# Rescheduling of the windowed GNN path: edge-basis preparation beside the table rows, pair building, early second-pass sums, and a split final normalization

A Trainium2 kernel in Tile, reviewed for correctness before it was run.

## The reference

~~~python
import numpy as np
import jax
import jax.numpy as jnp
def _softmax(x, axis=-1):
    return jax.nn.softmax(x, axis=axis)
def _gelu(x):
    return jax.nn.gelu(x, approximate=True)
def _silu(x):
    return jax.nn.silu(x)
def _sigmoid(x):
    return jax.nn.sigmoid(x)
def _layernorm(x, axis=-1, eps=1e-05):
    m = jnp.mean(x, axis=axis, keepdims=True)
    v = jnp.var(x, axis=axis, keepdims=True)
    return (x - m) / jnp.sqrt(v + eps)
def _scatter_add(tgt, idx, src, axis=0):
    return tgt.at[idx].add(src)
def _segment_sum(src, seg, n):
    return jax.ops.segment_sum(src, seg, n)
kernel_name = 'mk_gnn_resnorm_d1_gnn_r8_2b60a8'
def setup_inputs(seed: int=0):
    np.random.seed(seed)
    _w = jnp.asarray
    def _rec_inputs():
        import jax
        import jax.numpy as jnp
        _gk = jax.random.key(seed)
        x = -8.776e-05 + 1 * jax.random.normal(jax.random.fold_in(_gk, 1), (1250, 512), jnp.float32)
        src = jax.random.randint(jax.random.fold_in(_gk, 2), (40000,), 0, 1250, jnp.int32)
        dst = jax.random.randint(jax.random.fold_in(_gk, 3), (40000,), 0, 1250, jnp.int32)
        _o = jnp.argsort(dst, stable=True)
        src = src[_o]
        dst = dst[_o]
        edge_attr_3 = -0.000369394 + 0.57735 * jax.random.normal(jax.random.fold_in(_gk, 11), (40000, 3), jnp.float32)
        edge_weight = jax.random.uniform(jax.random.fold_in(_gk, 13), (40000,), jnp.float32, 0.0, 1.39999)
        return (x, src, dst, edge_attr_3, edge_weight)
    x, src, dst, edge_attr_3, edge_weight = _rec_inputs()
    def _L0_gnn_setup():
        import jax, jax.numpy as jnp
        import numpy as np
        N_NODES = 1250
        N_EDGES = 20000
        R_CUT = 1.4415
        N_RBF = 20
        def silu(x):
            return x * jax.nn.sigmoid(x)
        def _painn_block(x, edge_index, edge_attr1, edge_attr2, W1, b1, W2, b2, W3, b3, U, V, Wu1, bu1, Wu2, bu2):
            src, dst = (edge_index[0], edge_index[1])
            E = src.shape[0]
            x_j = x[src]
            v_j = x_j[:, :384].reshape(E, 128, 3)
            s_j = x_j[:, 384:]
            s_j = silu(s_j @ W1 + b1) @ W3 + b3
            r = edge_attr2[:, None]
            n = jnp.arange(1, N_RBF + 1, dtype=x.dtype)
            rbf = jnp.sqrt(2.0 / R_CUT) * jnp.sin(n * jnp.pi * r / R_CUT) / r
            cutoff = 0.5 * (jnp.cos(jnp.pi * r / R_CUT) + 1.0) * (r < R_CUT)
            edge_basis = rbf * cutoff @ W2 + b2
            split = s_j * edge_basis
            s1, s2, s3 = (split[:, :128], split[:, 128:256], split[:, 256:])
            v_msg = v_j * s1[:, :, None] + s3[:, :, None] * edge_attr1[:, None, :]
            msg = jnp.concatenate([v_msg.reshape(E, 384), s2], axis=1)
            x = x + jax.ops.segment_sum(msg, dst, num_segments=N_NODES)
            x_j = x[src]
            v = x_j[:, :384].reshape(E, 3, 128)
            v = v @ U
            v_V = v @ V
            v = v.reshape(E, 128, 3)
            v_V = v_V.reshape(E, 128, 3)
            norm = jnp.linalg.norm(v_V, axis=2)
            s = x_j[:, 384:]
            h = silu(jnp.concatenate([norm, s], axis=1) @ Wu1 + bu1) @ Wu2 + bu2
            s1, s2, s3 = (h[:, :128], h[:, 128:256], h[:, 256:])
            v = v * s1[:, :, None]
            dot = jnp.einsum('ijk,ijk->ij', v, v_V)
            scal = dot + s3
            msg = jnp.concatenate([v.reshape(E, 384), scal], axis=1)
            x = x + jax.ops.segment_sum(msg, dst, num_segments=N_NODES)
            return x
        key = jax.random.key(seed)
        ks = jax.random.split(key, 12)
        x = jax.random.normal(ks[0], (N_NODES, 512), jnp.float32)
        edge_index = jax.random.randint(ks[1], (2, N_EDGES), 0, N_NODES, dtype=jnp.int64)
        ea1 = jax.random.normal(ks[2], (N_EDGES, 3), jnp.float32)
        edge_attr1 = ea1 / jnp.linalg.norm(ea1, axis=1, keepdims=True)
        edge_attr2 = jax.random.uniform(ks[3], (N_EDGES,), jnp.float32) * 1.3 + 0.1
        def lin(k, fi, fo):
            return (jax.random.normal(k, (fi, fo), jnp.float32) / np.sqrt(fi)).astype(jnp.float32)
        return {'x': x, 'edge_index': edge_index, 'edge_attr1': edge_attr1, 'edge_attr2': edge_attr2, 'W1': lin(ks[4], 128, 128), 'b1': jnp.zeros(128, jnp.float32), 'W2': lin(ks[5], 20, 384), 'b2': jnp.zeros(384, jnp.float32), 'W3': lin(ks[6], 128, 384), 'b3': jnp.zeros(384, jnp.float32), 'U': lin(ks[7], 128, 128), 'V': lin(ks[8], 128, 128), 'Wu1': lin(ks[9], 256, 128), 'bu1': jnp.zeros(128, jnp.float32), 'Wu2': lin(ks[10], 128, 384), 'bu2': jnp.zeros(384, jnp.float32)}
    _L0_gnn_all = _L0_gnn_setup()
    _L0_gnn_in = {k: v for k, v in _L0_gnn_all.items() if k in ('W1', 'b1', 'W2', 'b2', 'W3', 'b3', 'U', 'V', 'Wu1', 'bu1', 'Wu2', 'bu2')}
    del _L0_gnn_all
    return {'x': x, 'src': src, 'dst': dst, 'edge_attr_3': edge_attr_3, 'edge_weight': edge_weight, 'L0_gnn_W1': _L0_gnn_in['W1'], 'L0_gnn_b1': _L0_gnn_in['b1'], 'L0_gnn_W2': _L0_gnn_in['W2'], 'L0_gnn_b2': _L0_gnn_in['b2'], 'L0_gnn_W3': _L0_gnn_in['W3'], 'L0_gnn_b3': _L0_gnn_in['b3'], 'L0_gnn_U': _L0_gnn_in['U'], 'L0_gnn_V': _L0_gnn_in['V'], 'L0_gnn_Wu1': _L0_gnn_in['Wu1'], 'L0_gnn_bu1': _L0_gnn_in['bu1'], 'L0_gnn_Wu2': _L0_gnn_in['Wu2'], 'L0_gnn_bu2': _L0_gnn_in['bu2']}
def reference(x, src, dst, edge_attr_3, edge_weight, L0_gnn_W1, L0_gnn_b1, L0_gnn_W2, L0_gnn_b2, L0_gnn_W3, L0_gnn_b3, L0_gnn_U, L0_gnn_V, L0_gnn_Wu1, L0_gnn_bu1, L0_gnn_Wu2, L0_gnn_bu2):
    import jax
    import jax.numpy as jnp
    def _L0_gnn_ref(x, edge_index, edge_attr1, edge_attr2, W1, b1, W2, b2, W3, b3, U, V, Wu1, bu1, Wu2, bu2):
        import jax, jax.numpy as jnp
        import numpy as np
        N_NODES = 1250
        N_EDGES = 20000
        R_CUT = 1.4415
        N_RBF = 20
        def silu(x):
            return x * jax.nn.sigmoid(x)
        def _painn_block(x, edge_index, edge_attr1, edge_attr2, W1, b1, W2, b2, W3, b3, U, V, Wu1, bu1, Wu2, bu2):
            src, dst = (edge_index[0], edge_index[1])
            E = src.shape[0]
            x_j = x[src]
            v_j = x_j[:, :384].reshape(E, 128, 3)
            s_j = x_j[:, 384:]
            s_j = silu(s_j @ W1 + b1) @ W3 + b3
            r = edge_attr2[:, None]
            n = jnp.arange(1, N_RBF + 1, dtype=x.dtype)
            rbf = jnp.sqrt(2.0 / R_CUT) * jnp.sin(n * jnp.pi * r / R_CUT) / r
            cutoff = 0.5 * (jnp.cos(jnp.pi * r / R_CUT) + 1.0) * (r < R_CUT)
            edge_basis = rbf * cutoff @ W2 + b2
            split = s_j * edge_basis
            s1, s2, s3 = (split[:, :128], split[:, 128:256], split[:, 256:])
            v_msg = v_j * s1[:, :, None] + s3[:, :, None] * edge_attr1[:, None, :]
            msg = jnp.concatenate([v_msg.reshape(E, 384), s2], axis=1)
            x = x + jax.ops.segment_sum(msg, dst, num_segments=N_NODES)
            x_j = x[src]
            v = x_j[:, :384].reshape(E, 3, 128)
            v = v @ U
            v_V = v @ V
            v = v.reshape(E, 128, 3)
            v_V = v_V.reshape(E, 128, 3)
            norm = jnp.linalg.norm(v_V, axis=2)
            s = x_j[:, 384:]
            h = silu(jnp.concatenate([norm, s], axis=1) @ Wu1 + bu1) @ Wu2 + bu2
            s1, s2, s3 = (h[:, :128], h[:, 128:256], h[:, 256:])
            v = v * s1[:, :, None]
            dot = jnp.einsum('ijk,ijk->ij', v, v_V)
            scal = dot + s3
            msg = jnp.concatenate([v.reshape(E, 384), scal], axis=1)
            x = x + jax.ops.segment_sum(msg, dst, num_segments=N_NODES)
            return x
        return _painn_block(x, edge_index, edge_attr1, edge_attr2, W1, b1, W2, b2, W3, b3, U, V, Wu1, bu1, Wu2, bu2)
    edge_index = jnp.stack([src, dst])
    x = _layernorm(x + _L0_gnn_ref(x, edge_index, edge_attr_3, edge_weight, L0_gnn_W1, L0_gnn_b1, L0_gnn_W2, L0_gnn_b2, L0_gnn_W3, L0_gnn_b3, L0_gnn_U, L0_gnn_V, L0_gnn_Wu1, L0_gnn_bu1, L0_gnn_Wu2, L0_gnn_bu2), axis=-1)
    return x
_drawn_inputs = setup_inputs
def setup_inputs(seed=0):
    import zlib
    import numpy as np
    out = dict(_drawn_inputs(seed))
    spreads = {'L0_gnn_b1': (0.0, 0.1),
     'L0_gnn_b2': (0.0, 0.347),
     'L0_gnn_b3': (0.0, 0.1),
     'L0_gnn_bu1': (0.0, 2.0),
     'L0_gnn_bu2': (0.0, 2.0)}
    factors = {}
    for name, (base, spread) in spreads.items():
        noise = np.random.default_rng([zlib.crc32(name.encode()), seed]).standard_normal(out[name].shape)
        drawn = base * np.exp(spread * noise) if base else spread * noise
        out[name] = jnp.asarray(drawn.astype(out[name].dtype))
    for name, factor in factors.items():
        out[name] = (out[name] * factor).astype(out[name].dtype)
    return out
~~~

## The kernel before

This version passed the check below.

Parts that the change does not touch are left out, as marked.

~~~python
import math
from contextlib import ExitStack
import numpy as np
import concourse.bass as bass
import concourse.tile as tile
from concourse import mybir
from concourse._compat import with_exitstack
F32 = mybir.dt.float32
F16 = mybir.dt.float16
BF16 = mybir.dt.bfloat16
F32R = mybir.dt.float32r
I32 = mybir.dt.int32
AF = mybir.ActivationFunctionType
ALU = mybir.AluOpType
AX = mybir.AxisListType
PSUM = bass.MemoryType.PSUM
P = 128
C = 128
V = 3 * C
R_CUT = 1.4415
N_RBF = 20
EPS = 1e-05
MAGIC = 12582912.0
TWO_PI = float(np.nextafter(np.float32(2.0 * math.pi), np.float32(0.0)))
NORM = 0.5 * math.sqrt(2.0 / R_CUT)
FEAT = 32
BIAS_ROWS = 33
CHUNK = 512
TPC = CHUNK // P
CPG = 4
SHARE = 16
MARGIN = 8
WIN = SHARE + 2 * MARGIN
GSPAN = CPG * SHARE
REACH = GSPAN - SHARE + WIN
KEPT = P - 2 * MARGIN
LOW = 256
PARTS = 5
PACK = 4096.0
REC = 8
GROUP = 4
LEAD = 3
LAG = 2
# ... lines 44 to 69 left out
):
# ... lines 71 to 73 left out
    NB = -(-n_nodes // P)
    tail = n_nodes - (NB - 1) * P
    NCH = -(-n_edges // CHUNK)
    NGR = -(-NCH // CPG)
    NCP = NGR * CPG
# ... lines 79 to 84 left out
    const = ctx.enter_context(tc.tile_pool(name="const", bufs=1))
    fields = ctx.enter_context(tc.tile_pool(name="fields", bufs=1))
    sh.counts = fields.tile([P, NB, NGR * GSPAN + REACH - GSPAN], F16, name="counts")
# ... lines 88 to 92 left out
    front = front_scope.enter_context(tc.tile_pool(name="front", bufs=1))
    ps_front = front_scope.enter_context(tc.tile_pool(name="ps_front", bufs=1, space=PSUM))
# ... lines 95 to 107 left out
    def numbers(shape, pattern, base, step, name):
        t = const.tile(shape, F32, name=name)
# ... lines 110 to 116 left out
    dst_r = front.tile([NCP, CHUNK], I32, name="dst_r")
    nc.gpsimd.memset(dst_r[unfilled:, :], inside)
    load_edges(dst_r, dst)
    sh.store = const.tile([P, NB * width * 3 // 2], F32, name="store")
    sh.xt = sh.store[:, : NB * width].rearrange("p (b f) -> p b f", f=width)
    last = n_nodes + MARGIN - (NB - 1) * P
    warm = const.tile([P, 1], F32, name="warm")
# ... lines 124 to 133 left out
    diff = front.tile([P, P], I32)
# ... lines 135 to 141 left out
    def load(engine, ap, shape, name):
        t = const.tile(shape, F32, name=name)
# ... lines 144 to 151 left out
    bias_f = front.tile([BIAS_ROWS, V + 2 * C], F32, name="bias_f")
# ... lines 153 to 164 left out
    w2_sb = const.tile([P, V], F32)
# ... lines 166 to 179 left out
    ident = const.tile([P, P], F32)
    nc.vector.tensor_scalar(ident, diff, 0.0, None, op0=ALU.is_equal)
    share = front.tile([NCP, 1], F32)
# ... lines 183 to 185 left out
    ones = const.tile([P, P], F32)
    nc.vector.memset(ones, 1.0)
    sh.ones_r = const.tile([BIAS_ROWS, P], F32R, name="ones_r")
# ... lines 189 to 191 left out
    row_i = front.tile([P, 1], I32)
    nc.vector.tensor_copy(row_i, part)
    nc.vector.tensor_scalar(row_i, row_i, -WIN, None, op0=ALU.bitwise_and)
    place = front.tile([P, 3], F32)
# ... lines 196 to 205 left out
    sh.sel = const.tile([P, 2, P], F32, name="sel")
    for k in range(2):
        nc.vector.tensor_scalar(sh.sel[:, k, :], lane, place[:, k : k + 1], None, op0=ALU.is_equal)
    local_r = front.tile([NCP, CHUNK], F32)
    nc.vector.tensor_scalar(local_r, dst_r, share, None, op0=ALU.subtract)
    ends = front.tile([NCP, 2], F32)
    nc.vector.tensor_reduce(ends[:, 0:1], local_r, AX.X, ALU.min)
    nc.vector.tensor_reduce(ends[:, 1:2], local_r, AX.X, ALU.max)
    misses = front.tile([NCP, 1], F32)
# ... lines 215 to 218 left out
    missed_i = fields.tile([1, 1], I32)
    missed = ps_front.tile([1, 1], F32)
    nc.tensor.matmul(missed, misses, ones[:NCP, 0:1], start=True, stop=True)
    nc.vector.tensor_copy(missed_i, missed)
    sh.local = fields.tile([P, NGR, TPC * CPG], F32, name="local")
    sh.weight = fields.tile([P, NGR, TPC * CPG], F32, name="weight")
    sh.attr = fields.tile([P, NGR, TPC * CPG, 3], F32, name="attr")
    sh.src_i = fields.tile([P, NGR, TPC * CPG], I32, name="src_i")
    sh.src_f = fields.tile([P, NGR, TPC * CPG], F32, name="src_f")
    def by_tile(ps, t, col, per, to):
        tp = ps.tile([P, TPC, P], F32, name="tp", bufs=2)
# ... lines 230 to 237 left out
    def turn_s(b0, n):
        tp = ps_front.tile([P, 4 * P], F32, name="xs", bufs=2)
        for b in range(n):
            nc.tensor.transpose(tp[:, b * P : (b + 1) * P], sh.xt[:, b0 + b, V:], ident)
        s_t = front.tile([C, 4 * P], F32, name="s_t", bufs=3)
        nc.vector.tensor_copy(s_t[:, : n * P], tp[:, : n * P])
        s_ts.append(s_t)
    def inner_layer(s_t, b0, n):
        hp = ps_front.tile([C, 4 * P], F32, name="hp", bufs=2)
# ... lines 247 to 259 left out
    sh.bias = const.tile([BIAS_ROWS, V + 2 * C], F32R, name="bias")
# ... lines 261 to 269 left out
    with in_windows.Else():
        general(tc, sh)
def places(sh, b):
    low = MARGIN if b == 0 else 0
    return low, min(P, sh.n_nodes + MARGIN - b * P), b * P - MARGIN + low
def by_sixteen(n):
    whole = n // 16 * 16
    return [(first, end) for first, end in ((0, whole), (whole, n)) if end > first]
# ... lines 278 to 288 left out
def turns(nc, rbf, r, half_n, n):
    ratio = rbf.tile([P, n], F32, name="ratio")
    nc.vector.tensor_scalar(ratio, r, 1.0 / R_CUT, 1.0, op0=ALU.mult, op1=ALU.min)
    turn = rbf.tile([P, n, N_RBF + 1], F32, name="turn")
# ... lines 293 to 298 left out
    whole = rbf.tile([P, n, N_RBF + 1], F32, name="whole")
# ... lines 300 to 302 left out
def waves(nc, rbf, turn, n):
    wave = rbf.tile([P, n, N_RBF + 1], F32, name="wave")
    nc.scalar.activation(wave, turn, AF.Sin, scale=TWO_PI)
    return wave
def damp(nc, rbf, r, wave, basis, n):
    inv = rbf.tile([P, n], F32, name="inv")
    nc.vector.reciprocal(inv, r)
    nc.vector.scalar_tensor_tensor(inv, r, R_CUT, inv, op0=ALU.is_lt, op1=ALU.mult)
    cut = rbf.tile([P, n], F32, name="cut")
# ... lines 312 to 318 left out
def second_table(tc, sh):
    nc = tc.nc
    NB, width, x1, ident = sh.NB, sh.width, sh.x1, sh.ident
    with tc.tile_pool(name="upd1", bufs=1) as one, tc.tile_pool(
        name="upd2", bufs=1
    ) as two, tc.tile_pool(name="ps_upd", bufs=1, space=PSUM) as ps_upd:
        vu = one.tile([P, NB, V], F32)
        vv = one.tile([P, NB, V], F32)
        s_t = one.tile([C, NB, P], F32)
        length = one.tile([P, NB, C], F32)
        for b in range(NB):
            tp = ps_upd.tile([P, 4, P], F32, name="tp", bufs=2)
            for i in range(4):
                nc.tensor.transpose(tp[:, i, :], x1[:, b, i * C : (i + 1) * C], ident)
            x_t = two.tile([P, 3, P], F32)
            nc.vector.tensor_copy(x_t, tp[:, :3, :])
            nc.scalar.copy(s_t[:, b, :], tp[:, 3, :])
            vu_p = ps_upd.tile([P, 3, C], F32)
            vut_p = ps_upd.tile([C, 3, P], F32)
# ... lines 338 to 344 left out
            vu_t = two.tile([C, 3, P], F32)
            nc.vector.tensor_copy(vu_t, vut_p)
            vv_p = ps_upd.tile([P, 3, C], F32)
# ... lines 348 to 351 left out
            square = two.tile([P, V], F32)
# ... lines 353 to 357 left out
        for b in range(NB):
            np_ = ps_upd.tile([P, P], F32, name="tp", bufs=2)
            nc.tensor.transpose(np_, length[:, b, :], ident)
            n_t = two.tile([C, P], F32)
            nc.vector.tensor_copy(n_t, np_)
            hp = ps_upd.tile([C, P], F32)
            nc.tensor.matmul(hp, sh.wu1_sb[:, 0, :], n_t, start=True, stop=False)
            nc.tensor.matmul(hp, sh.wu1_sb[:, 1, :], s_t[:, b, :], start=False, stop=True)
            h_t = two.tile([C, P], F32)
            nc.scalar.activation(h_t, hp, AF.Silu, bias=sh.bu1_sb)
            sp = ps_upd.tile([P, 2, C], F32)
# ... lines 369 to 372 left out
            s13 = two.tile([P, 2, C], F32)
            nc.vector.tensor_add(s13, sp, sh.bu2_sb)
            row = two.tile([P, width], F32)
# ... lines 376 to 380 left out
            prod = two.tile([P, V], F32)
            nc.vector.tensor_mul(prod, row[:, :V], vv[:, b, :])
            dot = two.tile([P, C], F32)
# ... lines 384 to 388 left out
def normalize(tc, sh, pool, row, y, low, high, node):
    nc = tc.nc
    stats = pool.tile([P, 6], F32, name="stats")
    nc.vector.bn_stats(stats, row)
    moments = pool.tile([P, 2], F32, name="moments")
    nc.vector.bn_aggr(moments, stats)
    scale = pool.tile([P, 1], F32, name="scale")
# ... lines 396 to 403 left out
def first_table(tc, sh):
    nc = tc.nc
    NB = sh.NB
    with tc.tile_pool(name="node1", bufs=1) as one, tc.tile_pool(
        name="node2", bufs=2
    ) as two, tc.tile_pool(name="ps_node", bufs=2, space=PSUM) as ps_node:
        s_t = one.tile([C, NB * P], F32)
        h_t = one.tile([C, NB * P], F32)
        for b0 in range(0, NB, 4):
            n = min(4, NB - b0)
            cols = slice(b0 * P, (b0 + n) * P)
            tp = ps_node.tile([P, 4 * P], F32)
# ... lines 416 to 418 left out
            hp = ps_node.tile([C, 4 * P], F32)
            nc.tensor.matmul(hp[:, : n * P], sh.w1_sb, s_t[:, cols], start=True, stop=True)
            nc.scalar.activation(h_t[:, cols], hp[:, : n * P], AF.Silu, bias=sh.b1_sb)
        for b in range(NB):
            pp = ps_node.tile([P, V], F32)
            nc.tensor.matmul(pp, sh.ones[0:1, :], sh.b3_sb, start=True, stop=False)
            nc.tensor.matmul(pp, h_t[:, b * P : (b + 1) * P], sh.w3_sb, start=False, stop=True)
            table_row(nc, sh, pp, b, two.tile([P, V + 2 * C], F32, name="row"))
def table_row(nc, sh, pp, b, row):
    nc.scalar.copy(row[:, V:], pp[:, C:])
    nc.vector.tensor_mul(
# ... lines 430 to 434 left out
def windowed(tc, sh):
# ... lines 436 to 439 left out
    NP = NB * P
    BANK = 512
    EPG = TPC * CPG
    ROWS = 4
    assert NP == PARTS * LOW and P == 2 * GSPAN and WIN == 2 * SHARE and NGR == 2 * NB
    assert LOW == 2 * P and PARTS * REACH <= BANK and sh.n_nodes + MARGIN <= NP
    def lanes(g, i, j):
        c = g * CPG + j
        if c >= NCH:
            return 0
        n = CHUNK if c < NCH - 1 else last_rows
        return max(0, min(P, n - i * P))
    batches = [(g, i) for g in range(NGR) for i in range(TPC) if lanes(g, i, 0)]
    NT = len(batches)
    def tiles(g, i):
        return [j for j in range(CPG) if lanes(g, i, j)]
    def runs(g, i):
        out = []
        for j in tiles(g, i):
            if out and lanes(g, i, out[-1][-1]) == lanes(g, i, j):
                out[-1].append(j)
            else:
                out.append([j])
        return [(slice(js[0], js[-1] + 1), len(js), lanes(g, i, js[0])) for js in out]
    def group_rows(g):
        return max(j + 1 for j in range(CPG) if lanes(g, 0, j)) * WIN
# ... lines 466 to 475 left out
    with tc.tile_pool(name="msg", bufs=4) as pool, tc.tile_pool(
        name="rbf", bufs=1
    ) as rbf, tc.manual_schedule(), ExitStack() as banks:
        number = pool.tile([P, LOW], F16, name="number", bufs=1)
# ... lines 480 to 483 left out
        turn = pool.tile([P, 2, N_RBF, EPG], F32, name="turn", bufs=1)
        NE = NGR * EPG
        every = sh.weight.rearrange("p g t -> p (g t)")
        inv = pool.tile([P, V], F32, name="vv", bufs=1)[:, :NE]
        ratio = pool.tile([P, NE], F32, name="ratio", bufs=1)
        quarter = pool.tile([P, 1], F32, name="quarter", bufs=1)
        fade = pool.tile([P, NE], F32, name="fade", bufs=1)
        src_f = sh.src_f.rearrange("p g t -> p (g t)")
        low = pool.tile([P, NE], F32, name="low", bufs=1)
        worth, less = every, src_f
        magic = pool.tile([P, 2], F32, name="magic", bufs=1)
        column = pool.tile([P, NE, 2], F16, name="column", bufs=1)
        part = pool.tile([P, V], F32, name="square", bufs=1)[:, :NE]
        def ratios():
            nc.vector.tensor_scalar(ratio, every, 1.0 / R_CUT, 1.0, op0=ALU.mult, op1=ALU.min)
            nc.vector.memset(quarter, 0.25 * TWO_PI)
            nc.scalar.activation(fade, ratio, AF.Sin, bias=quarter, scale=-0.5 * TWO_PI)
        def fades(part):
            if part == 0:
                nc.vector.reciprocal(inv, every)
                return
            nc.vector.scalar_tensor_tensor(inv, every, R_CUT, inv, op0=ALU.is_lt, op1=ALU.mult)
            nc.vector.tensor_scalar(fade, fade, NORM, NORM, op0=ALU.mult, op1=ALU.add)
            nc.vector.tensor_mul(fade, fade, inv)
        def floors(to, size):
            nc.vector.tensor_scalar(
                to, src_f, 1.0 / size, -0.5 + 0.5 / size, op0=ALU.mult, op1=ALU.add
            )
            nc.vector.tensor_scalar(to, to, MAGIC, MAGIC, op0=ALU.add, op1=ALU.subtract)
        def split_sources(step):
            if step == 0:
                floors(part, LOW)
                nc.vector.scalar_tensor_tensor(
                    column, part[:, :, None].to_broadcast([P, NE, 2]), float(WIN),
                    sh.local.rearrange("p g t -> p (g t)")[:, :, None].to_broadcast([P, NE, 2]),
                    op0=ALU.mult, op1=ALU.add,
                )
                return
            floors(worth, P)
            nc.vector.scalar_tensor_tensor(
                low, worth, float(P), src_f, op0=ALU.mult, op1=ALU.subtract
            )
            nc.vector.scalar_tensor_tensor(
                worth, part, -2.0, worth, op0=ALU.mult, op1=ALU.add
            )
            nc.vector.tensor_scalar(worth, worth, PACK - 1.0, 1.0, op0=ALU.mult, op1=ALU.add)
            nc.vector.tensor_scalar(less, worth, -1.0, None, op0=ALU.mult)
            for k in range(2):
                nc.vector.memset(magic[:, k : k + 1], (MAGIC, -MAGIC)[k])
        sums = {1: pool.tile([P, width], F32, name="sums_1", bufs=2)}
        nc.gpsimd.memset(sums[1][P - WIN :, :], 0.0)
        def work():
            return ps_work.tile([P, BANK], F32, name="work")
        rows_of, msgs, onehots, turned, hots, spread = {}, {}, {}, {}, {}, {}
        aggs, adjs, ebs, pairs = {}, {}, {}, {}
        def gather(t):
            g, i = batches[t]
            rows_t = pool.tile([P, CPG, V + 2 * C], F32, name="rows_t", bufs=ROWS)
# ... lines 542 to 552 left out
        def make_turns(g, n, part):
            shape = [P, n, N_RBF, EPG]
            args = turn[:, :n].rearrange("p g n t -> p (g n t)")
            if part == 0:
                share = ratio[:, g * EPG : (g + n) * EPG].rearrange("p (g t) -> p g t", t=EPG)
                nc.vector.tensor_mul(
# ... lines 559 to 561 left out
            elif part == 1:
                wholes[g] = rbf.tile([P, 2 * N_RBF * EPG], F32, name="whole")[:, : n * N_RBF * EPG]
                nc.vector.tensor_scalar(
                    wholes[g], args, MAGIC, MAGIC, op0=ALU.add, op1=ALU.subtract
                )
            else:
                nc.vector.tensor_sub(args, args, wholes.pop(g))
                nc.scalar.activation(args, args, AF.Sin, scale=TWO_PI)
        wholes = {}
        basis = pool.tile([P, EPG, FEAT], F32, name="basis", bufs=1)
        nc.gpsimd.memset(basis[:, :, N_RBF:], 0.0)
        nc.gpsimd.memset(basis[:, :, N_RBF], 1.0)
        def make_basis(g):
            nc.vector.tensor_mul(
                basis[:, :, :N_RBF],
                turn[:, (g + 1) % 2 if g else 0].rearrange("p n t -> p t n"),
                fade[:, g * EPG : (g + 1) * EPG, None].to_broadcast([P, EPG, N_RBF]),
            )
        def turn_basis(g):
# ... lines 581 to 586 left out
            turned[g] = pool.tile([P, TPC, P], F32, name="basis_t", bufs=2)
            nc.scalar.copy(turned[g].rearrange("p i e -> p (i e)"), tp)
        def make_hot(g):
            hot = pool.tile([P, EPG, WIN], F32, name="hot", bufs=2)
# ... lines 591 to 597 left out
        def make_spread(g, half):
            if half == 0:
                spread[g] = pool.tile([P, EPG, 3, WIN], F32, name="spread", bufs=2)
# ... lines 601 to 607 left out
        def mark_sources(t):
            g, i = batches[t]
            one = pool.tile([P, CPG, P], F16, name="one", bufs=3)
            for j in tiles(g, i):
                e = g * EPG + i * CPG + j
                nc.scalar.activation(one[:, j, :], number[:, :P], AF.Abs, bias=low[:, e : e + 1])
            for j in tiles(g, i):
                e = g * EPG + i * CPG + j
                nc.scalar.activation(
                    one[:, j, :], one[:, j, :], AF.Relu,
                    scale=less[:, e : e + 1], bias=worth[:, e : e + 1],
                )
            onehots[t] = one
        def edge_factors(t):
            g, i = batches[t]
            eb = ps_work.tile([P, CPG, BANK], F32, name="eb")
# ... lines 624 to 630 left out
        def messages(t):
            g, i = batches[t]
            eb, rows_t = ebs.pop(t), rows_of.pop(t)
            msg = pool.tile([P, CPG, V + 2 * C], F32, name="msg", bufs=2)
            for js, n, m in runs(g, i):
                nc.vector.tensor_mul(msg[:m, js, V:], rows_t[:m, js, V:], eb[:m, js, C:V])
                nc.vector.tensor_mul(
                    msg[:m, js, :V].rearrange("p t (k c) -> p t k c", k=3),
                    rows_t[:m, js, :V].rearrange("p t (k c) -> p t k c", k=3),
                    eb[:m, js, None, :C].to_broadcast([m, n, 3, C]),
                )
            msgs[t] = msg
        def make_pair(t):
            g, i = batches[t]
            pair = pool.tile([P, CPG, PARTS * WIN], F16, name="pair", bufs=2)
            for js, n, m in runs(g, i):
                e = g * EPG + i * CPG + js.start
                shape = [m, n, PARTS * WIN // 2, 2]
                nc.vector.tensor_tensor(
                    pair[:m, js, :].rearrange("p t (l h) -> p t l h", h=2),
                    number[:m, : PARTS * WIN].rearrange("p (l h) -> p l h", h=2)[
                        :, None
# ... lines 653 to 657 left out
        def add_messages(t):
            g, i = batches[t]
            if i == 0:
                aggs[g] = ps_sum.tile([P, width], F32, name="agg")
            agg, msg, js = aggs[g], msgs.pop(t), tiles(g, i)
            for j in js:
                m = lanes(g, i, j)
                nc.tensor.matmul(
# ... lines 666 to 668 left out
            for c in range(3):
                for j in js:
                    m = lanes(g, i, j)
                    nc.tensor.matmul(
                        agg[j * WIN : (j + 1) * WIN, c * C : (c + 1) * C],
                        spread[g][:m, i * CPG + j, c, :], msg[:m, j, width:],
                        start=False, stop=(i == last_tile(g, j) and c == 2),
                        skip_group_check=True,
                    )
        def count_links(t):
            g, i = batches[t]
            if i == 0:
                adjs[g] = ps_sum.tile([P, BANK], F32, name="adj")
            adj, one, pair, js = adjs[g], onehots.pop(t), pairs.pop(t), tiles(g, i)
            to = adj[:, : PARTS * REACH].rearrange("s (p n) -> s p n", n=REACH)
            for j in js:
                m = lanes(g, i, j)
                at = j * SHARE
                nc.tensor.matmul(
                    to[:, :, at : at + WIN], one[:m, j, :],
                    pair[:m, j, :].rearrange("e (p n) -> e p n", n=WIN),
                    start=(i == 0 and j == js[0]), stop=(i == last_tile(g, j)),
                    skip_group_check=True,
                )
        def close_group(g):
            agg, rows = aggs.pop(g), group_rows(g)
            if g % 2 == 0:
                assert rows == P
                sums[g] = pool.tile([P, width], F32, name="sums_0", bufs=1)
                nc.scalar.copy(sums[g], agg)
            else:
                if g + 2 < NGR:
                    assert rows == P
                    sums[g + 2] = pool.tile([P, width], F32, name="sums_1", bufs=2)
# ... lines 703 to 709 left out
            high = pool.tile([P, PARTS, REACH], F32, name="high", bufs=1)[:, :, : reach(g)]
            nc.scalar.activation(high, adj, AF.Identity, scale=1.0 / PACK, bias=magic[:, 0:1])
            both = pool.tile([P, 2, PARTS, REACH], F16, name="both", bufs=1)[:, :, :, : reach(g)]
# ... lines 713 to 741 left out
        def take_block(b):
            blk, xb = blks.pop(b), sh.xt[:, b, :]
            x1 = pool.tile([P, width], F32, name="x1", bufs=2)
# ... lines 745 to 754 left out
        def turn_nodes(b):
# ... lines 756 to 760 left out
            x_t = pool.tile([P, 4, P], F32, name="x_t", bufs=1)
            nc.scalar.copy(x_t.rearrange("p i n -> p (i n)"), tp)
            upd[b] = [x_t]
        def times_u(b):
# ... lines 765 to 770 left out
            vu = pool.tile([P, V], F32, name="vu", bufs=1)
            nc.scalar.copy(vu, vu_p[:, :V])
            upd[b].append(vu)
        def times_uv(b):
# ... lines 775 to 780 left out
            square = pool.tile([P, V], F32, name="square", bufs=1)
            nc.scalar.activation(square, vv_p[:, :V], AF.Square)
            vv = pool.tile([P, V], F32, name="vv", bufs=1)
# ... lines 784 to 795 left out
        def root(b):
            tp = upd[b].pop()
            n_t = pool.tile([C, P], F32, name="n_t", bufs=1)
# ... lines 799 to 806 left out
        def curve(b):
            vu, vv, hp = upd[b]
            h_t = pool.tile([C, P], F32, name="h_t", bufs=1)
# ... lines 810 to 815 left out
        def factors(b):
# ... lines 817 to 819 left out
            s1 = pool.tile([P, C], F32, name="s1", bufs=1)
            nc.scalar.copy(s1, sp[:, :C])
            upd[b].append(s1)
        def scale_row(b):
# ... lines 824 to 830 left out
            prod = pool.tile([P, V], F32, name="square", bufs=1)
# ... lines 832 to 847 left out
        ACCS = 1 + 2 + CPG
        def accumulator(b):
            if b == ACCS + 1:
                return work()
            if b in (0, ACCS):
                return ps_sum.tile([P, width], F32, name="agg")
            if b in (1, ACCS + 2):
                return ps_sum.tile([P, BANK], F32, name="adj")
            if b == 2:
                return ps_sum.tile([P, BANK], F32, name="begun")
            if b == 3:
                held["eb"] = ps_work.tile([P, CPG, BANK], F32, name="eb")
            return held["eb"][:, b - 3, :]
        def five_rows(name, bufs):
            to = pool.tile([P, CPG, V + 2 * C], F32, name=name, bufs=bufs)
# ... lines 863 to 865 left out
        def load_x(first):
            n = min(5, NB - first)
            to = five_rows("rows_t", ROWS)
            if first == 0:
                nc.gpsimd.memset(to[:MARGIN, 0, :], 0.0)
            cols = slice(0, width)
            for b in range(first, first + n):
# ... lines 873 to 878 left out
        def load_rest(first):
# ... lines 880 to 882 left out
            for k in range(n):
                b = first + k
                rows = places(sh, b)[1]
                rest[b] = to[:, k, :]
                nc.gpsimd.tensor_add(rest[b][:rows], rest[b][:rows], kept.pop(b)[:rows])
                if b in partial:
                    nc.gpsimd.tensor_add(rest[b], rest[b], partial.pop(b))
        def products(acc, b, first, end, start, stop):
            for a in range(first, end):
                for k in range(3):
                    nc.tensor.matmul(
                        acc, counts[:, a, b * P : (b + 1) * P], table2(a, k),
                        start=(start and a == first and k == 0),
                        stop=(stop and a == end - 1 and k == 2),
                    )
        begun, partial = {}, {}
        def begin_out(b, a, last, kept):
            if a == 0:
                accs[b] = ps_sum.tile([P, BANK], F32, name="begun")
            products(accs[b], b, a, a + 1, a == 0, last and not kept)
            if last and not kept:
                partial[b] = pool.tile([P, width], F32, name=f"begun_{b}", bufs=1)
                nc.scalar.copy(partial[b], accs.pop(b))
        def add_out(b, first, end):
            new = b not in accs
            if new:
                accs[b] = accumulator(b)
            products(accs[b], b, first, end, new, end == NB)
        def end_out(b):
            row = rest.pop(b)
            nc.vector.tensor_add(row, row, accs.pop(b))
            normalize(tc, sh, pool, row, row, *places(sh, b))
        last_step = {}
        for t, (g, _) in enumerate(batches):
            last_step[g] = t
        first, early, late, dve = {}, {}, {}, {}
        def at(when, step, fn, *args):
            when.setdefault(step, []).append((fn, args))
        def pair_turns(g, part, t):
            n = min(2, NGR - g)
            if n > 0:
                at(dve, t, make_turns, g, n, part)
        for k in range(3):
            pair_turns(1, k, 0)
        for g in range(NGR):
            at(early, last_step[g] + 1, close_group, g)
            at(dve, last_step[g] + 1, add_counts, g)
        for t, (g, i) in enumerate(batches):
            if t + 1 < NT:
                at(early, t, mark_sources, t + 1)
            if g + 1 < NGR:
                if g % 2:
                    if i == 0:
                        at(dve, t, make_hot, g + 1)
                        at(early, t, turn_basis, g + 1)
                    elif i == 1:
                        at(dve, t, make_spread, g + 1, 0)
                        pair_turns(g + 2, 0, t)
                    elif i == 2:
                        at(dve, t, make_spread, g + 1, 1)
                else:
                    if i == 1:
                        at(dve, t, make_hot, g + 1)
                    elif i == 2:
                        at(dve, t, make_basis, g + 1)
                        at(dve, t, make_spread, g + 1, 0)
                    elif i == 3:
                        at(first, t, turn_basis, g + 1)
                        at(dve, t, make_spread, g + 1, 1)
                        if g + 2 < NGR:
                            at(dve, t, make_basis, g + 2)
        begin, begins, ends = 0, [], {}
        for b in range(NB):
            begin = max(last_step[2 * b + 1] + 1, begin + 8)
            at(late, begin, sum_block, b)
            at(dve, begin + 1, take_block, b)
            at(dve, begin + 2, keep_rest, b)
            at(early, begin + 2, turn_nodes, b)
            at(early, begin + 3, times_u, b)
            at(late, begin + 3, times_uv, b)
            at(late, begin + 4, lengths, b)
            at(first, begin + 5, root, b)
            at(early, begin + 5, hidden, b)
            at(first, begin + 6, curve, b)
            at(early, begin + 6, factors, b)
            at(dve, begin + 7, scale_row, b)
            at(first, begin + 8, end_row, b)
            begins.append(begin)
            ends[b] = end = begin + 8
            steps = (1, 4, 5, 6) if end < NT else (0, 0, 0, 0)
            for when, step, fn, *args in (
                (first, steps[0], part_row, b, 0), (dve, steps[1], less_part, b),
                (late, steps[2], part_row, b, 1), (dve, steps[3], part_row, b, 2),
            ):
                at(when if end < NT else dve, end + step, fn, *args)
        for g in range(3, NGR, 2):
            pair_turns(g, 1, last_step[g - 2])
            pair_turns(g, 2, last_step[g - 2] + 1)
        for c, b in zip(range(3, NB), (0, 1, 3, 4, 5, 6, 2)):
            n = begun[b] = c - 1
            for a in range(n):
                t = begins[c - 1] + (a * (CPG + 3) // (n - 1))
                at(early, t, begin_out, b, a, a == n - 1, c == NB - 1)
        free = last_step[NGR - 1] + 2
        for first_b in range(0, NB, 5):
            at(dve, free, load_x, first_b)
            at(dve, free + 1 if first_b + 5 < NB else ends[NB - 1] - 5, load_rest, first_b)
        old = NB - 1
        units = [(b, a) for a in range(old) for b in range(ACCS) if a >= begun.get(b, 0)]
        spare = [(when, step) for step in range(free, ends[NB - 1] + 1) for when in (first, early, late)]
        for n, (b, a) in enumerate(units):
            when, step = spare[n * len(spare) // len(units)]
            at(when, step, add_out, b, a, a + 1)
        def run(when, step):
            for fn, args in when.get(step, []):
                fn(*args)
        att_r, src_r, wgt_r = sh.att_r, sh.src_r, sh.wgt_r
        def turn_weights():
            sh.by_tile(ps_rows, wgt_r, 0, 1, sh.weight)
        def turn_sources():
            nc.vector.tensor_scalar(src_r, src_r.bitcast(I32), float(MARGIN), None, op0=ALU.add)
            sh.by_tile(ps_rows, src_r, 0, 1, sh.src_f)
            nc.vector.tensor_copy(sh.src_i, sh.src_f)
        def turn_attr(k):
            sh.by_tile(ps_rows, att_r, k, 3, sh.attr[:, :, :, k])
        uv_sb = pool.tile([C, C], F32, name="uv", bufs=1)
        with tc.tile_pool(name="ps_rows", bufs=1, space=PSUM) as ps_rows:
            turns_of = lambda: [make_turns(0, 1, k) for k in range(3)]
            beside = {
                1: (turn_weights, ratios), 2: (turns_of,), 3: (turn_sources,),
                4: (lambda: turn_attr(0),), 5: (lambda: turn_attr(1), lambda: fades(0)),
                6: (lambda: turn_attr(2),),
            }
            for b in range(NB):
                if b % 4 == 0:
                    name, bufs = (("rows_t", ROWS), ("msg", 2), ("msg", 2))[b // 4]
                    row = pool.tile([P, CPG, V + 2 * C], F32, name=name, bufs=bufs)
                pp = ps_rows.tile([P, BANK], F32, name="pp", bufs=4)[:, :V]
                nc.tensor.matmul(pp, sh.ones_r, sh.bias[:, :V], start=True, stop=False)
                nc.tensor.matmul(
                    pp, sh.h_t[:, b * P : (b + 1) * P], sh.w3_sb, start=False, stop=True
                )
                table_row(nc, sh, pp, b, row[:, b % 4, :])
                for fn in beside.get(b, ()):
                    fn()
            fades(1)
            make_basis(0)
            make_hot(0)
            split_sources(0)
# ... lines 1032 to 1034 left out
            ut_p = ps_rows.tile([C, C], F32, name="ut")
            nc.tensor.transpose(ut_p, sh.u_sb, ident)
            ut = pool.tile([C, P], F32, name="n_t", bufs=1)
            nc.scalar.copy(ut, ut_p)
            uv_p = ps_rows.tile([C, C], F32, name="uv_p")
            nc.tensor.matmul(uv_p, ut, sh.v_sb, start=True, stop=True)
            nc.scalar.copy(uv_sb, uv_p)
        ps_work = banks.enter_context(tc.tile_pool(name="ps_work", bufs=1, space=PSUM))
        ps_sum = banks.enter_context(tc.tile_pool(name="ps_sum", bufs=1, space=PSUM))
        turn_basis(0)
        mark_sources(0)
        ahead = 2
        for t in range(min(ahead, NT)):
            gather(t)
        edge_factors(0)
        for t in range(max(*early, *late, *dve) + 1):
            if t + ahead < NT:
                gather(t + ahead)
            if t < NT:
                messages(t)
            if t < NT:
                make_pair(t)
            run(first, t)
            if 1 <= t <= NT:
                add_messages(t - 1)
                count_links(t - 1)
            run(early, t)
            if t + 1 < NT:
                edge_factors(t + 1)
            run(late, t)
            run(dve, t)
        for b in range(ACCS):
            add_out(b, old, NB)
        assert NB == ACCS + 3
        add_out(ACCS + 1, begun.get(ACCS + 1, 0), NB)
        end_out(0)
        add_out(ACCS, begun.get(ACCS, 0), NB)
        end_out(1)
        add_out(ACCS + 2, begun.get(ACCS + 2, 0), NB)
        for b in (*range(2, ACCS), ACCS + 1, ACCS, ACCS + 2):
            end_out(b)
def general(tc, sh):
    with ExitStack() as ctx:
        _general(ctx, tc, sh)
def _general(ctx, tc, sh):
# ... lines 1080 to 1086 left out
    nc.scalar.dma_start(sh.xt[: sh.tail, NB - 1, :], sh.x[(NB - 1) * P :, :])
    nc.sync.dma_start(sh.b3_sb, sh.b3.rearrange("(o f) -> o f", o=1))
    first_table(tc, sh)
    EP = max(p for p in range(1, P + 1) if n_edges % p == 0)
    EJ = n_edges // EP
    NG = n_edges // (GROUP * P) + NB
    NT = NG * GROUP
    edges = ctx.enter_context(tc.tile_pool(name="edges", bufs=1))
    sh.bu2_sb = edges.tile([P, 2, C], F32, name="bu2_sb")
    for h, first in ((0, 0), (1, 2 * C)):
        part_of = bass.AP(tensor=sh.bu2.tensor, offset=sh.bu2.offset + first, ap=[[0, P], [1, C]])
        nc.sync.dma_start(sh.bu2_sb[:, h, :], part_of)
    x1 = sh.x1 = sh.xt
    xt = edges.tile([P, NB, width], F32)
# ... lines 1101 to 1106 left out
    sort_pool = sort_scope.enter_context(tc.tile_pool(name="sort", bufs=1))
    dst_i = sort_pool.tile([EP, EJ], I32)
    nc.sync.dma_start(dst_i, sh.dst.rearrange("(p j) -> p j", p=EP))
    src_e = sort_pool.tile([EP, EJ], I32)
    nc.sync.dma_start(src_e, sh.src.rearrange("(p j) -> p j", p=EP))
    attr_e = sort_pool.tile([EP, EJ, 3], F32)
    nc.sync.dma_start(attr_e, sh.edge_attr.rearrange("(p j) k -> p j k", p=EP))
    assert EJ <= sh.NGR * TPC * CPG
    weight_e = sh.weight.rearrange("p g t -> p (g t)")[:EP, :EJ]
    nc.sync.dma_start(weight_e, sh.edge_weight.rearrange("(p j) -> p j", p=EP))
    before = edges.tile([P, P], F32)
    diff = sort_pool.tile([P, P], I32)
    nc.gpsimd.iota(diff, pattern=[[1, P]], base=0, channel_multiplier=-1)
    nc.vector.tensor_scalar(before, diff, 0.0, None, op0=ALU.is_gt)
    ones = sort_pool.tile([P, EJ], F32)
    nc.vector.memset(ones, 1.0)
    group_no = edges.tile([P, NG], F32)
# ... lines 1124 to 1127 left out
    zeros = edges.tile([P, width], F32)
    nc.vector.memset(zeros, 0.0)
    records = tc.dram_tile([P * NT, REC], F32, name="records")
    sums1 = tc.dram_tile([NG * P, width], F32, name="sums1")
    sums2 = tc.dram_tile([NG * P, width], F32, name="sums2")
    slots = edges.tile([P, NT, REC], F32)
# ... lines 1134 to 1137 left out
    blk_i = sort_pool.tile([EP, EJ], I32)
    nc.vector.tensor_scalar(blk_i, dst_i, 7, None, op0=ALU.logical_shift_right)
    low_i = sort_pool.tile([EP, EJ], I32)
    nc.vector.tensor_scalar(low_i, dst_i, P - 1, None, op0=ALU.bitwise_and)
    rec_e = sort_pool.tile([EP, EJ, REC], F32)
# ... lines 1143 to 1147 left out
    mine = sort_pool.tile([EP, NB, EJ], F32)
    upto = sort_pool.tile([EP, NB, EJ], F32)
# ... lines 1150 to 1154 left out
    total = sort_pool.tile([EP, NB], F32)
    nc.vector.tensor_copy(total, upto[:, :, EJ - 1])
    start = edges.tile([P, NB], F32)
    end = edges.tile([P, NB], F32)
    first = sort_pool.tile([EP, NB], F32)
    with tc.tile_pool(name="ps_sort", bufs=1, space=PSUM) as ps_sort:
        rows_before = ps_sort.tile([EP, NB], F32)
        nc.tensor.matmul(rows_before, before[:EP, :EP], total, start=True, stop=True)
        count = ps_sort.tile([P, NB], F32)
        nc.tensor.matmul(count, ones[:EP, :P], total, start=True, stop=True)
        groups_i = edges.tile([P, NB], I32)
# ... lines 1166 to 1169 left out
        groups = edges.tile([P, NB], F32)
# ... lines 1171 to 1182 left out
    slot = sort_pool.tile([EP, EJ], F32)
    nc.vector.tensor_reduce(slot, upto.rearrange("p b j -> p j b"), AX.X, ALU.add)
    slot_i = sort_pool.tile([EP, EJ], I32)
    nc.vector.tensor_copy(slot_i, slot)
    tile_i = sort_pool.tile([EP, EJ], I32)
    nc.vector.tensor_scalar(tile_i, slot_i, 7, None, op0=ALU.logical_shift_right)
    lane_i = sort_pool.tile([EP, EJ], I32)
    nc.vector.tensor_scalar(lane_i, slot_i, P - 1, None, op0=ALU.bitwise_and)
    row_i = sort_pool.tile([EP, EJ], I32)
# ... lines 1192 to 1203 left out
    keep = edges.tile([P, NG], F32)
# ... lines 1205 to 1209 left out
    last_f = edges.tile([P, NB], F32)
    nc.vector.tensor_scalar(last_f, end, -1.0, float(P), op0=ALU.add, op1=ALU.mult)
    last_i = edges.tile([P, NB], I32)
# ... lines 1213 to 1216 left out
    for st in scatters:
        tc.add_manual_dep(got.ins, st.ins.name, sync, reason="it reads all edges' records")
    src_i = edges.tile([P, NT], I32)
    nc.vector.tensor_copy(src_i, slots[:, :, 5])
    basis = edges.tile([P, NT, FEAT], F32)
    nc.gpsimd.memset(basis[:, :, N_RBF:], 0.0)
    nc.gpsimd.memset(basis[:, :, N_RBF], 1.0)
    NQ = 8
    TQ = NT // NQ
    with tc.tile_pool(name="rbf", bufs=2) as rbf:
# ... lines 1227 to 1230 left out
    def edge_sums(table, sums, begin, finish, add, pool, ps_agg):
# ... lines 1232 to 1234 left out
        def close_group(g):
            total_g = pool.tile([P, width], F32, name="total_g", bufs=4)
# ... lines 1237 to 1241 left out
        for step in range(NT + LAG):
            t = step
            if t < NT:
                rows_t = pool.tile([P, wide], F32, name="rows_t", bufs=6)
# ... lines 1246 to 1252 left out
                hots[t] = pool.tile([P, P], F32, name="hot", bufs=4)
                nc.vector.tensor_scalar(hots[t], lane, slots[:, t, 4:5], None, op0=ALU.is_equal)
            t = step - LAG
            if t >= 0:
                g, i = divmod(t, GROUP)
                if i == 0:
                    aggs[g] = ps_agg.tile([P, width], F32, name="agg")
# ... lines 1260 to 1265 left out
        for b in range(NB):
            block = pool.tile([P, width], F32, name="block", bufs=4)
# ... lines 1268 to 1274 left out
    with tc.tile_pool(name="msg", bufs=4) as pool, tc.tile_pool(
        name="ps_agg", bufs=2, space=PSUM
    ) as ps_agg, tc.tile_pool(name="ps_eb", bufs=4, space=PSUM) as ps_eb, tc.tile_pool(
        name="ps_bt", bufs=2, space=PSUM
    ) as ps_bt, tc.manual_schedule():
        basis_t, ebs, msgs = {}, {}, {}
        def turn_basis(g):
            tp = ps_bt.tile([P, P], F32, name="tp")
# ... lines 1283 to 1285 left out
            basis_t[g] = pool.tile([P, P], F32, name="basis_t")
            nc.scalar.copy(basis_t[g], tp)
        def edge_factors(t):
# ... lines 1289 to 1291 left out
            ebs[t] = ps_eb.tile([P, V], F32, name="eb")
# ... lines 1293 to 1296 left out
        def begin1(t, rows_t):
# ... lines 1298 to 1300 left out
            msg = pool.tile([P, V + 2 * C], F32, name="msg")
            nc.vector.tensor_mul(msg[:, V:], rows_t[:, V:], eb[:, C:])
            along = pool.tile([P, V], F32, name="along")
# ... lines 1304 to 1330 left out
    with tc.tile_pool(name="fin", bufs=3) as pool, tc.tile_pool(
        name="ps_fin", bufs=2, space=PSUM
    ) as ps_agg:
        nc.vector.tensor_add(xt, xt, x1)
        def add2(b, block):
            nc.vector.tensor_add(x1[:, b, :], xt[:, b, :], block)
            n = P if b < NB - 1 else sh.tail
            y = pool.tile([P, width], F32, name="y")
# ... lines 1339 to 1342 left out
_INS = [
# ... lines 1344 to 1347 left out
_OUTS = [((1250, 512), "float32")]
def kernel(**inputs):
# ... lines 1350 to 1353 left out
    for name in _INS:
        a = np.ascontiguousarray(inputs[name])
        arrays[f"in_{name}_dram"] = a
        args.append(
            nc.dram_tensor(
# ... lines 1359 to 1361 left out
    for i, (shape, dtype) in enumerate(_OUTS):
        args.append(
            nc.dram_tensor(
# ... lines 1365 to 1372 left out
~~~

## The change

The change keeps the arithmetic and moves work to where the engines have room. The sine activation of the first group and the cosine activation, which covers all groups, are gathered after the table-row loop, and the vector steps that feed them are spread over its trips. The early partial sums of the second message pass are packed differently: block 0 now shares a span of eight steps with block 4, and the first span is left free. The final layer norm is split into a statistics half and an apply half, so that ScalarE and VectorE overlap across blocks, with the last scaling done by a ScalarE Identity activation.

~~~diff
--- before.py
+++ after.py
@@ -496,8 +496,9 @@
         part = pool.tile([P, V], F32, name="square", bufs=1)[:, :NE]
         def ratios():
             nc.vector.tensor_scalar(ratio, every, 1.0 / R_CUT, 1.0, op0=ALU.mult, op1=ALU.min)
             nc.vector.memset(quarter, 0.25 * TWO_PI)
+        def cosines():
             nc.scalar.activation(fade, ratio, AF.Sin, bias=quarter, scale=-0.5 * TWO_PI)
         def fades(part):
             if part == 0:
                 nc.vector.reciprocal(inv, every)
@@ -563,10 +564,11 @@
                 wholes[g] = rbf.tile([P, 2 * N_RBF * EPG], F32, name="whole")[:, : n * N_RBF * EPG]
                 nc.vector.tensor_scalar(
                     wholes[g], args, MAGIC, MAGIC, op0=ALU.add, op1=ALU.subtract
                 )
-            else:
+            elif part == 2:
                 nc.vector.tensor_sub(args, args, wholes.pop(g))
+            if part == 3 or part == 2 and g > 0:
                 nc.scalar.activation(args, args, AF.Sin, scale=TWO_PI)
         wholes = {}
         basis = pool.tile([P, EPG, FEAT], F32, name="basis", bufs=1)
         nc.gpsimd.memset(basis[:, :, N_RBF:], 0.0)
@@ -633,8 +635,10 @@
             eb, rows_t = ebs.pop(t), rows_of.pop(t)
             msg = pool.tile([P, CPG, V + 2 * C], F32, name="msg", bufs=2)
             for js, n, m in runs(g, i):
                 nc.vector.tensor_mul(msg[:m, js, V:], rows_t[:m, js, V:], eb[:m, js, C:V])
+            make_pair(t)
+            for js, n, m in runs(g, i):
                 nc.vector.tensor_mul(
                     msg[:m, js, :V].rearrange("p t (k c) -> p t k c", k=3),
                     rows_t[:m, js, :V].rearrange("p t (k c) -> p t k c", k=3),
                     eb[:m, js, None, :C].to_broadcast([m, n, 3, C]),
@@ -907,12 +911,30 @@
             new = b not in accs
             if new:
                 accs[b] = accumulator(b)
             products(accs[b], b, first, end, new, end == NB)
+        ending = {}
         def end_out(b):
             row = rest.pop(b)
             nc.vector.tensor_add(row, row, accs.pop(b))
-            normalize(tc, sh, pool, row, row, *places(sh, b))
+            stats = pool.tile([P, 6], F32, name="stats")
+            nc.vector.bn_stats(stats, row)
+            moments = pool.tile([P, 2], F32, name="moments")
+            nc.vector.bn_aggr(moments, stats)
+            scale = pool.tile([P, 2], F32, name="scale")
+            nc.vector.tensor_scalar(scale[:, 0:1], moments[:, 1:2], EPS, None, op0=ALU.add)
+            nc.scalar.activation(scale[:, 0:1], scale[:, 0:1], AF.Sqrt)
+            ending[b] = row, moments, scale
+        def norm_out(b):
+            row, moments, scale = ending.pop(b)
+            nc.vector.reciprocal(scale[:, 0:1], scale[:, 0:1])
+            nc.vector.tensor_scalar(
+                scale[:, 1:2], moments[:, 0:1], scale[:, 0:1], -1.0, op0=ALU.mult, op1=ALU.mult
+            )
+            nc.scalar.activation(row, row, AF.Identity, scale=scale[:, 0:1], bias=scale[:, 1:2])
+            low, high, node = places(sh, b)
+            for i, j in by_sixteen(high - low):
+                nc.sync.dma_start(sh.out[node + i : node + j, :], row[low + i : low + j, :])
         last_step = {}
         for t, (g, _) in enumerate(batches):
             last_step[g] = t
         first, early, late, dve = {}, {}, {}, {}
@@ -977,13 +999,15 @@
                 at(when if end < NT else dve, end + step, fn, *args)
         for g in range(3, NGR, 2):
             pair_turns(g, 1, last_step[g - 2])
             pair_turns(g, 2, last_step[g - 2] + 1)
-        for c, b in zip(range(3, NB), (0, 1, 3, 4, 5, 6, 2)):
-            n = begun[b] = c - 1
-            for a in range(n):
-                t = begins[c - 1] + (a * (CPG + 3) // (n - 1))
-                at(early, t, begin_out, b, a, a == n - 1, c == NB - 1)
+        for c, of in zip(range(4, NB), ((1,), (3,), (0, 4), (5,), (6,), (2,))):
+            for k, b in enumerate(of):
+                n = begun[b] = c - 1 if k == len(of) - 1 else c - 2
+                begin, long = begins[c - 1] + 4 * k, 8 // len(of)
+                for a in range(n):
+                    t = begin + a * (long - 1) // (n - 1)
+                    at(early, t, begin_out, b, a, a == n - 1, c == NB - 1)
         free = last_step[NGR - 1] + 2
         for first_b in range(0, NB, 5):
             at(dve, free, load_x, first_b)
             at(dve, free + 1 if first_b + 5 < NB else ends[NB - 1] - 5, load_rest, first_b)
@@ -998,21 +1022,22 @@
                 fn(*args)
         att_r, src_r, wgt_r = sh.att_r, sh.src_r, sh.wgt_r
         def turn_weights():
             sh.by_tile(ps_rows, wgt_r, 0, 1, sh.weight)
+        def number_sources():
+            nc.vector.tensor_scalar(src_r, src_r.bitcast(I32), float(MARGIN), None, op0=ALU.add)
         def turn_sources():
-            nc.vector.tensor_scalar(src_r, src_r.bitcast(I32), float(MARGIN), None, op0=ALU.add)
             sh.by_tile(ps_rows, src_r, 0, 1, sh.src_f)
             nc.vector.tensor_copy(sh.src_i, sh.src_f)
         def turn_attr(k):
             sh.by_tile(ps_rows, att_r, k, 3, sh.attr[:, :, :, k])
         uv_sb = pool.tile([C, C], F32, name="uv", bufs=1)
         with tc.tile_pool(name="ps_rows", bufs=1, space=PSUM) as ps_rows:
-            turns_of = lambda: [make_turns(0, 1, k) for k in range(3)]
             beside = {
-                1: (turn_weights, ratios), 2: (turns_of,), 3: (turn_sources,),
-                4: (lambda: turn_attr(0),), 5: (lambda: turn_attr(1), lambda: fades(0)),
-                6: (lambda: turn_attr(2),),
+                0: (turn_weights, number_sources), 2: (turn_sources, ratios),
+                4: (lambda: turn_attr(0), lambda: make_turns(0, 1, 0)),
+                5: (lambda: turn_attr(1), lambda: make_turns(0, 1, 1)),
+                6: (lambda: turn_attr(2), lambda: make_turns(0, 1, 2)),
             }
             for b in range(NB):
                 if b % 4 == 0:
                     name, bufs = (("rows_t", ROWS), ("msg", 2), ("msg", 2))[b // 4]
@@ -1024,8 +1049,11 @@
                 )
                 table_row(nc, sh, pp, b, row[:, b % 4, :])
                 for fn in beside.get(b, ()):
                     fn()
+            cosines()
+            make_turns(0, 1, 3)
+            fades(0)
             fades(1)
             make_basis(0)
             make_hot(0)
             split_sources(0)
@@ -1051,10 +1079,8 @@
             if t + ahead < NT:
                 gather(t + ahead)
             if t < NT:
                 messages(t)
-            if t < NT:
-                make_pair(t)
             run(first, t)
             if 1 <= t <= NT:
                 add_messages(t - 1)
                 count_links(t - 1)
@@ -1070,10 +1096,14 @@
         end_out(0)
         add_out(ACCS, begun.get(ACCS, 0), NB)
         end_out(1)
         add_out(ACCS + 2, begun.get(ACCS + 2, 0), NB)
-        for b in (*range(2, ACCS), ACCS + 1, ACCS, ACCS + 2):
-            end_out(b)
+        order = (*range(ACCS), ACCS + 1, ACCS, ACCS + 2)
+        for k in range(2, NB):
+            norm_out(order[k - 2])
+            end_out(order[k])
+        norm_out(order[-2])
+        norm_out(order[-1])
 def general(tc, sh):
     with ExitStack() as ctx:
         _general(ctx, tc, sh)
 def _general(ctx, tc, sh):
~~~

## The check

The check is the build for the chip, then a run in the instruction-level simulator with its race detector on. The run must end, and the outputs must be finite and agree with the reference within bounds. The ways it can end:

A. it passes
B. a data race: two accesses to the same memory (SBUF, PSUM or DRAM) that nothing orders, a PSUM bank conflict among them
C. a semaphore race: a wait that different increments can meet, or an increment or clear that is not ordered with a wait and can change what the wait sees
D. deadlock or hang: instructions wait on each other for ever, whether the build finds the cycle, the simulator stops, or the run times out
E. NaN or inf turns up in an output or on the way
F. wrong values: finite, but they differ from the reference by more than the check allows
G. a read of memory that was never written or still holds another tile's data, or an access out of bounds
H. the build refuses the kernel: no space, an operand or instruction that the hardware rules do not allow, or a check of the builder such as low-precision accumulation
I. the chip stops the program with an error

## The review, before the run

Sizes used: NB=10, NCH=79, NGR=20, NT=80, `last_step[g]`=4g+3, `begins[b]`=8b+8, `ends[9]`=88, `free`=81, ACCS=7.

**Early sums (least trusted).** `begin_out(b, a)` must be issued after `part_row(a, 2)`, which runs in `dve` at `ends[a]+6` = `begins[a+1]+6`.
- c=4, b=1: a=0,1,2 at offsets 0,3,7 from `begins[3]`. Row 2 is ready after dve at +6, so +7 is late enough.
- c=5, b=3: offsets 0,2,4,7. The last index again falls at +7.
- c=6, b=0: n=c-2=4, offsets 0..3 from `begins[5]`. Row 3 was ready at `begins[4]+6`.
- c=6, b=4: n=5, offsets 4,4,5,6,7. Row 4 is ready at +6 and read at +7.
- c=7, 8, 9: the last a is always at +7. For c=9 that is step 79, and row 7 is complete at 78.

The destination counts of block b are complete after group 2b+1, before each of these reads.

**The `begun` bank.** This tag has one slot. Block 0 copies it out at step 51, before block 4 first writes it at 52. Block 4 finishes at 55, before c=7 starts at 56. Only b=2 is kept (`c == NB - 1`), so `accumulator(2)` is not needed. The `begun_{b}` tiles are still those of 0,1,3,4,5,6, so their space is unchanged. All are filled by step 71, before `load_rest` at 82 and 83.

**Coverage.** `begun` = {1:3, 3:4, 0:4, 4:5, 5:6, 6:7, 2:8}. `units` has 26 entries over 24 spare slots and covers exactly `begun[b]`..8; source 9 is added after the loop. Nothing is missed or added twice.

**Moved first allocations.** Unit (1,3) now takes `adj` in `first` at 81; its last reader, `add_counts(19)`, is in dve at 80. Unit (3,4) now takes `eb` in `late` at 81; the last edge reader is `messages(79)`. It precedes (4,5), so `held["eb"]` exists. Row 8's parts are in dve at 80, before every unit with a=8.

**Final normalization.** Tags `stats`, `moments` and `scale` rotate over four buffers. At most two blocks wait in `ending`, and the slot reused by end number k belongs to k-4, already applied. `end_out(0)` still precedes `add_out(ACCS, …)` on `agg`, and `end_out(1)` still precedes `add_out(ACCS + 2, …)` on `adj`. `order` lists all ten blocks; the loop and two trailing calls apply each once.

The activation gives row·s + (−mean·s), the same norm. The Trainium skill "ScalarE: Activation LUTs" allows per-partition scale and bias operands and an fp32 multiply-add, so rounding is harmless. In-place `row` is elementwise, and the DMA follows it in dependency order. Ranges match `places`: block 0 writes 120 rows, and block 9 writes 106 rows ending at node 1250. `bn_stats` already read all 128 lanes before.

**Front loop.** `turn_weights` (b=0) precedes `ratios` (b=2), which precedes parts 0, 1, 2 at b=4, 5, 6. `wholes[0]` is made at 5 and popped at 6. Part 3 runs Sin once for g=0; for g>0, `part == 2 and g > 0` keeps subtract and Sin together. `quarter` is set before `cosines`. `fades(0)` and `fades(1)` still read `every` before `split_sources(1)` can overwrite its alias `worth`, assuming that call sits in the unshown lines after `split_sources(0)`. `number_sources` runs once, before `turn_sources`. PSUM tags there are unchanged: 4 `pp`, 2 `tp`, `ut`, `uv_p`, eight banks.

**Pair building.** `make_pair(t)` inside `messages(t)` is still called once per t<80. `pair` has two buffers, and t-2 was consumed by `count_links` in step t-1. The eb tile is read by both loops before any new eb is written.

**Builder rules.** `tensor_scalar` takes one pointer and one immediate. `scale` grows to 8 bytes, a negligible addition. What is left is the unseen helper code, which the change does not touch.

A 92%, B 1%, C 1%, D 2%, E 0.5%, F 2%, G 1%, H 0.5%, I 0%.

Forecast: A

## The result

The version passed the check. It also gave the right result on a Trainium2 chip.

## An earlier try

An earlier version of this change read memory that it had not written, or went out of bounds:

~~~text
RuntimeError: Attempt to read data for sbuf tensor counts_61 (id: 6) accessed memory that's partially uninitialized
~~~

From that version to this one:

~~~diff
--- before.py
+++ after.py
@@ -994,19 +994,19 @@
             steps = (1, 4, 5, 6) if end < NT else (0, 0, 0, 0)
             for when, step, fn, *args in (
                 (first, steps[0], part_row, b, 0), (dve, steps[1], less_part, b),
                 (late, steps[2], part_row, b, 1), (dve, steps[3], part_row, b, 2),
             ):
                 at(when if end < NT else dve, end + step, fn, *args)
         for g in range(3, NGR, 2):
             pair_turns(g, 1, last_step[g - 2])
             pair_turns(g, 2, last_step[g - 2] + 1)
-        for c, of in zip(range(4, NB), ((1,), (3,), (4, 5), (6,), (7,), (2,))):
+        for c, of in zip(range(4, NB), ((1,), (3,), (0, 4), (5,), (6,), (2,))):
             for k, b in enumerate(of):
                 n = begun[b] = c - 1 if k == len(of) - 1 else c - 2
                 begin, long = begins[c - 1] + 4 * k, 8 // len(of)
                 for a in range(n):
                     t = begin + a * (long - 1) // (n - 1)
                     at(early, t, begin_out, b, a, a == n - 1, c == NB - 1)
         free = last_step[NGR - 1] + 2
         for first_b in range(0, NB, 5):
             at(dve, free, load_x, first_b)
~~~

## Why

**The early sums are decided by the earlier try.** `products` reads `counts[:, a, b * P : (b + 1) * P]`, so two things must be ready: the counts for destination block b and the table row for source a.

Counts: a group advances `GSPAN` = 64 columns and reaches `REACH` = 80. Block b's 128 columns are therefore whole only after group 2b+1. `at(dve, last_step[g] + 1, add_counts, g)` with `last_step[g]` = 4g+3 puts that at step 8b+8, which is `begins[b]`. The body of `add_counts` is left out, so the column ranges are inferred from the constants and the shape of `counts`.

The earlier try listed `((1,), (3,), (4, 5), (6,), (7,), (2,))`. Its c=7 entry started block 6 at `begins[6]` = 56 in `early`, while `add_counts(13)` runs at 56 in `dve`. The step loop calls `run(early, t)` before `run(dve, t)`. By the inferred ranges, group 12 had filled columns 768 to 847 and columns 848 to 895 were still unwritten. That fits "partially uninitialized" on `counts_61`. Block 7 at step 64 had the same fault. Blocks 4 (48 against 40) and 5 (52 against 48) did not.

The passing list `((1,), (3,), (0, 4), (5,), (6,), (2,))` puts completion against first read as follows:

| block | counts complete (`dve`) | first read (`early`) |
|---|---|---|
| 1 | 16 | 32 |
| 3 | 32 | 40 |
| 0 | 8 | 48 |
| 4 | 40 | 52 |
| 5 | 48 | 56 |
| 6 | 56 | 64 |
| 2 | 24 | 72 |

**Source rows have the thinner margin.** `part_row(a, 2)` runs in `dve` at 8a+22. The last source of a full span is read at `begins[c - 1]` + 7 = 8c+7 with a = c-2, one step after the row is issued at 8c+6. Block 0, which shares its span, uses n = c-2 and reads row 3 at 51; the row was issued at 46. Giving block 0 n = c-1 would put row 4, issued at 54, under a read at 51 (not run).

**One bank, two blocks.** `ps_sum.tile([P, BANK], F32, name="begun")` serves blocks 0 and 4 in turn. Block 0 is copied to `partial` at 51 and block 4 first writes at 52. Only block 2, the last, is kept in the bank.

**Coverage.** `begun` is {1:3, 3:4, 0:4, 4:5, 5:6, 6:7, 2:8}. `units` and the closing `add_out` calls take over at exactly those sources.

**Split normalization.** `ending[b]` holds `row`, `moments` and `scale` for at most two blocks, and the pool has four buffers. Row times s, plus minus mean times s, is the reference's layer norm. `end_out(0)` and `end_out(1)` still come before the `add_out` calls that take the `agg` and `adj` banks again.

**Front loop.** `if part == 3 or part == 2 and g > 0:` gives the first group one Sin and every later pair one Sin. Running it at part 2 for g=0 as well would take the sine of a sine (not run). `cosines()` comes before `fades(1)`, which rescales `fade` in place.

**Not settled.** No run leaves out the pair, front-loop or normalization changes one at a time. Their safety rests on reading and on the whole version passing.

## On a chip

The version also gave the right result on a Trainium2 chip, as the result states. The Trainium skill "ScalarE: Activation LUTs" describes the `Sqrt` and `Sin` activations as table fits with error budgets and calls the one for sqrt loose. Nothing shown says whether the new schedule is faster.

## The review in hindsight

The forecast was right, and the review named the right place as least trusted: the early sums. Its work on the source rows ("Row 2 is ready after dve at +6, so +7 is late enough") holds for every span.

There is one real flaw. The other half of the same read was closed in a single sentence without steps: "The destination counts of block b are complete after group 2b+1, before each of these reads." The sentence is true. But this is the bound that the earlier try crossed, and the same sentence would have read as plausibly for that list. Setting 8b+8 in `dve` beside each start in `early` takes seven lines. It shows that block 6 is safe at 64 and would not be at 56.

## What to carry to other kernels

When work is moved earlier in a hand-written step schedule, write the completion step of every operand beside the first read, with the phase inside the step as well. Two calls at the same step number are ordered by which phase runs first, and inside one phase by the order of the `at` calls. Do this for each index of a read separately: here the source row and the destination column have different producers, and one list of blocks satisfied both while another broke only the second.
